# Layer zero: a separate drain schedule for the last three blocks, with the idle hidden-layer PSUM banks lent to the gate and up products

A Trainium2 kernel in raw Bass, reviewed for correctness before it was run.

## The reference

~~~python
import numpy as np
import jax
import jax.numpy as jnp
def _softmax(x, axis=-1):
    return jax.nn.softmax(x, axis=axis)
def _gelu(x):
    return jax.nn.gelu(x, approximate=True)
def _silu(x):
    return jax.nn.silu(x)
def _sigmoid(x):
    return jax.nn.sigmoid(x)
def _layernorm(x, axis=-1, eps=1e-05):
    m = jnp.mean(x, axis=axis, keepdims=True)
    v = jnp.var(x, axis=axis, keepdims=True)
    return (x - m) / jnp.sqrt(v + eps)
def _scatter_add(tgt, idx, src, axis=0):
    return tgt.at[idx].add(src)
def _segment_sum(src, seg, n):
    return jax.ops.segment_sum(src, seg, n)
kernel_name = 'mk_adaln_ffn_d2_seqx_r8_bc1cfe'
def setup_inputs(seed: int=0):
    np.random.seed(seed)
    _w = jnp.asarray
    def _rec_inputs():
        import jax
        import jax.numpy as jnp
        _rk = jax.random.key(seed)
        x = -7.109e-05 + 0.9999 * jax.random.normal(jax.random.fold_in(_rk, 1), (128, 32, 128), jnp.float32)
        _lenS = 32 - jax.random.randint(jax.random.fold_in(_rk, 7), (128,), 0, max(1, 32 // 4) + 1, jnp.int32)
        _lenS2 = 32 - jax.random.randint(jax.random.fold_in(_rk, 8), (128,), 0, max(1, 32 // 4) + 1, jnp.int32)
        itok_B_0_8 = jax.random.randint(jax.random.fold_in(_rk, 11), (128,), 0, 9, jnp.int32)
        itok_B_0_2 = jax.random.randint(jax.random.fold_in(_rk, 12), (128,), 0, 3, jnp.int32)
        return (x, itok_B_0_8, itok_B_0_2)
    x, itok_B_0_8, itok_B_0_2 = _rec_inputs()
    def _L0_cond_setup():
        import jax, jax.numpy as jnp
        import numpy as np
        LN_EPS = 1e-05
        key = jax.random.key(seed)
        ks = jax.random.split(key, 8)
        B, S, H, A, L = (32, 256, 128, 32, 10)
        return {'hidden_states': jax.random.normal(ks[0], (B, S, H), dtype=jnp.float32), 'language_ids': jax.random.randint(ks[1], (B,), 0, L, dtype=jnp.int64), 'W1': jax.random.normal(ks[2], (L, H, A), dtype=jnp.float32) * (1.0 / np.sqrt(H)), 'b1': jnp.zeros((L, A), dtype=jnp.float32), 'W2': jax.random.normal(ks[3], (L, A, H), dtype=jnp.float32) * (1.0 / np.sqrt(A)), 'b2': jnp.zeros((L, H), dtype=jnp.float32), 'gamma': jnp.ones((L, H), dtype=jnp.float32), 'beta': jnp.zeros((L, H), dtype=jnp.float32)}
    _L0_cond_all = _L0_cond_setup()
    _L0_cond_in = {k: v for k, v in _L0_cond_all.items() if k in ('W1', 'b1', 'W2', 'b2', 'gamma', 'beta')}
    del _L0_cond_all
    def _L0_ffn_setup():
        import jax, jax.numpy as jnp
        import numpy as np
        HIDDEN = 128
        INNER = 512
        def _weight_quant(w):
            scale = 1.0 / jnp.clip(jnp.mean(jnp.abs(w)), 1e-05)
            wq = jnp.clip(jnp.round(w * scale), -1.0, 1.0) / scale
            return w + jax.lax.stop_gradient(wq - w)
        def _act_quant(x):
            scale = 127.0 / jnp.clip(jnp.max(jnp.abs(x), axis=-1, keepdims=True), 1e-05)
            xq = jnp.clip(jnp.round(x * scale), -128.0, 127.0) / scale
            return x + jax.lax.stop_gradient(xq - x)
        def _bitlinear(x, w):
            return jnp.einsum('bsi,oi->bso', _act_quant(x), _weight_quant(w))
        key = jax.random.key(seed)
        k0, k1, k2, k3 = jax.random.split(key, 4)
        x = jax.random.normal(k0, (4, 256, HIDDEN), dtype=jnp.float32)
        w_gate = jax.random.normal(k1, (INNER, HIDDEN), dtype=jnp.float32) / np.sqrt(HIDDEN)
        w_up = jax.random.normal(k2, (INNER, HIDDEN), dtype=jnp.float32) / np.sqrt(HIDDEN)
        w_down = jax.random.normal(k3, (HIDDEN, INNER), dtype=jnp.float32) / np.sqrt(INNER)
        return {'x': x, 'w_gate': w_gate, 'w_up': w_up, 'w_down': w_down}
    _L0_ffn_all = _L0_ffn_setup()
    _L0_ffn_in = {k: v for k, v in _L0_ffn_all.items() if k in ('w_gate', 'w_up', 'w_down')}
    del _L0_ffn_all
    def _L1_cond_setup():
        import jax, jax.numpy as jnp
        import numpy as np
        B, S, D, F, E = (8, 256, 128, 512, 5)
        def _dense(x, wi_, wo_):
            return jax.nn.relu(x @ wi_) @ wo_
        key = jax.random.key(seed)
        ks = jax.random.split(key, 9)
        sc = 0.02
        return {'hidden_states': jax.random.normal(ks[0], (B, S, D), jnp.float32), 'type_label': jax.random.randint(ks[1], (B,), 0, E, jnp.int32), 'wi': jax.random.normal(ks[2], (E, D, F), jnp.float32) * sc, 'wo': jax.random.normal(ks[3], (E, F, D), jnp.float32) * sc, 'swi': jax.random.normal(ks[4], (2, D, F), jnp.float32) * sc, 'swo': jax.random.normal(ks[5], (2, F, D), jnp.float32) * sc, 'g1': jax.random.normal(ks[6], (3 * D, D), jnp.float32) * sc, 'g2': jax.random.normal(ks[7], (D, 3), jnp.float32) * sc}
    _L1_cond_all = _L1_cond_setup()
    _L1_cond_in = {k: v for k, v in _L1_cond_all.items() if k in ('wi', 'wo', 'swi', 'swo', 'g1', 'g2')}
    del _L1_cond_all
    def _L1_ffn_setup():
        import jax, jax.numpy as jnp
        import numpy as np
        D = 128
        H = 16
        DK = D // H
        E = 8
        DFF = 4 * D
        TOPK = 2
        EPS = 1e-05
        def _layernorm(x, g, b):
            m = jnp.mean(x, axis=-1, keepdims=True)
            v = jnp.mean(jnp.square(x - m), axis=-1, keepdims=True)
            return (x - m) * jax.lax.rsqrt(v + EPS) * g + b
        key = jax.random.key(seed)
        ks = jax.random.split(key, 16)
        s_in = 1.0 / np.sqrt(D)
        s_ff = 1.0 / np.sqrt(DFF)
        return {'x': jax.random.normal(ks[0], (2, 256, D), dtype=jnp.float32), 'ln1_g': jnp.ones((D,), jnp.float32), 'ln1_b': jnp.zeros((D,), jnp.float32), 'w_qkv': jax.random.normal(ks[1], (D, 3 * D), jnp.float32) * s_in, 'b_qkv': jnp.zeros((3 * D,), jnp.float32), 'w_o': jax.random.normal(ks[2], (D, D), jnp.float32) * s_in, 'b_o': jnp.zeros((D,), jnp.float32), 'ln2_g': jnp.ones((D,), jnp.float32), 'ln2_b': jnp.zeros((D,), jnp.float32), 'gate_w': jax.random.normal(ks[3], (D, E), jnp.float32) * s_in, 'gate_b': jnp.zeros((E,), jnp.float32), 'W1': jax.random.normal(ks[4], (E, D, DFF), jnp.float32) * s_in, 'b1': jnp.zeros((E, DFF), jnp.float32), 'W2': jax.random.normal(ks[5], (E, DFF, D), jnp.float32) * s_ff, 'b2': jnp.zeros((E, D), jnp.float32)}
    _L1_ffn_all = _L1_ffn_setup()
    _L1_ffn_in = {k: v for k, v in _L1_ffn_all.items() if k in ('ln1_g', 'ln1_b', 'w_qkv', 'b_qkv', 'w_o', 'b_o', 'ln2_g', 'ln2_b', 'gate_w', 'gate_b', 'W1', 'b1', 'W2', 'b2')}
    del _L1_ffn_all
    return {'x': x, 'itok_B_0_8': itok_B_0_8, 'itok_B_0_2': itok_B_0_2, 'L0_cond_W1': _L0_cond_in['W1'], 'L0_cond_b1': _L0_cond_in['b1'], 'L0_cond_W2': _L0_cond_in['W2'], 'L0_cond_b2': _L0_cond_in['b2'], 'L0_cond_gamma': _L0_cond_in['gamma'], 'L0_cond_beta': _L0_cond_in['beta'], 'L0_ffn_w_gate': _L0_ffn_in['w_gate'], 'L0_ffn_w_up': _L0_ffn_in['w_up'], 'L0_ffn_w_down': _L0_ffn_in['w_down'], 'L1_cond_wi': _L1_cond_in['wi'], 'L1_cond_wo': _L1_cond_in['wo'], 'L1_cond_swi': _L1_cond_in['swi'], 'L1_cond_swo': _L1_cond_in['swo'], 'L1_cond_g1': _L1_cond_in['g1'], 'L1_cond_g2': _L1_cond_in['g2'], 'L1_ffn_ln1_g': _L1_ffn_in['ln1_g'], 'L1_ffn_ln1_b': _L1_ffn_in['ln1_b'], 'L1_ffn_w_qkv': _L1_ffn_in['w_qkv'], 'L1_ffn_b_qkv': _L1_ffn_in['b_qkv'], 'L1_ffn_w_o': _L1_ffn_in['w_o'], 'L1_ffn_b_o': _L1_ffn_in['b_o'], 'L1_ffn_ln2_g': _L1_ffn_in['ln2_g'], 'L1_ffn_ln2_b': _L1_ffn_in['ln2_b'], 'L1_ffn_gate_w': _L1_ffn_in['gate_w'], 'L1_ffn_gate_b': _L1_ffn_in['gate_b'], 'L1_ffn_W1': _L1_ffn_in['W1'], 'L1_ffn_b1': _L1_ffn_in['b1'], 'L1_ffn_W2': _L1_ffn_in['W2'], 'L1_ffn_b2': _L1_ffn_in['b2']}
def reference(x, itok_B_0_8, itok_B_0_2, L0_cond_W1, L0_cond_b1, L0_cond_W2, L0_cond_b2, L0_cond_gamma, L0_cond_beta, L0_ffn_w_gate, L0_ffn_w_up, L0_ffn_w_down, L1_cond_wi, L1_cond_wo, L1_cond_swi, L1_cond_swo, L1_cond_g1, L1_cond_g2, L1_ffn_ln1_g, L1_ffn_ln1_b, L1_ffn_w_qkv, L1_ffn_b_qkv, L1_ffn_w_o, L1_ffn_b_o, L1_ffn_ln2_g, L1_ffn_ln2_b, L1_ffn_gate_w, L1_ffn_gate_b, L1_ffn_W1, L1_ffn_b1, L1_ffn_W2, L1_ffn_b2):
    import jax
    import jax.numpy as jnp
    def _L0_cond_ref(hidden_states, language_ids, W1, b1, W2, b2, gamma, beta):
        import jax, jax.numpy as jnp
        import numpy as np
        LN_EPS = 1e-05
        w1 = W1[language_ids]
        w2 = W2[language_ids]
        h = jnp.einsum('bsh,bha->bsa', hidden_states, w1) + b1[language_ids][:, None, :]
        h = jax.nn.relu(h)
        adapted = jnp.einsum('bsa,bah->bsh', h, w2) + b2[language_ids][:, None, :]
        x = hidden_states + adapted
        mean = jnp.mean(x, axis=-1, keepdims=True)
        var = jnp.mean(jnp.square(x - mean), axis=-1, keepdims=True)
        normed = (x - mean) * jax.lax.rsqrt(var + LN_EPS)
        return normed * gamma[language_ids][:, None, :] + beta[language_ids][:, None, :]
    def _L0_ffn_ref(x, w_gate, w_up, w_down):
        import jax, jax.numpy as jnp
        import numpy as np
        HIDDEN = 128
        INNER = 512
        def _weight_quant(w):
            scale = 1.0 / jnp.clip(jnp.mean(jnp.abs(w)), 1e-05)
            wq = jnp.clip(jnp.round(w * scale), -1.0, 1.0) / scale
            return w + jax.lax.stop_gradient(wq - w)
        def _act_quant(x):
            scale = 127.0 / jnp.clip(jnp.max(jnp.abs(x), axis=-1, keepdims=True), 1e-05)
            xq = jnp.clip(jnp.round(x * scale), -128.0, 127.0) / scale
            return x + jax.lax.stop_gradient(xq - x)
        def _bitlinear(x, w):
            return jnp.einsum('bsi,oi->bso', _act_quant(x), _weight_quant(w))
        gate = jax.nn.silu(_bitlinear(x, w_gate))
        up = _bitlinear(x, w_up)
        return _bitlinear(gate * up, w_down)
    def _L1_cond_ref(hidden_states, type_label, wi, wo, swi, swo, g1, g2):
        import jax, jax.numpy as jnp
        import numpy as np
        B, S, D, F, E = (8, 256, 128, 512, 5)
        def _dense(x, wi_, wo_):
            return jax.nn.relu(x @ wi_) @ wo_
        x = hidden_states
        s0 = _dense(x, swi[0], swo[0])
        s1 = _dense(x, swi[1], swo[1])
        wi_sel = wi[type_label]
        wo_sel = wo[type_label]
        h = jax.nn.relu(jnp.einsum('bsd,bdf->bsf', x, wi_sel))
        eo = jnp.einsum('bsf,bfd->bsd', h, wo_sel)
        gate_in = jnp.concatenate([eo[:, 0], s0[:, 0], s1[:, 0]], axis=-1)
        w = jax.nn.softmax(jax.nn.relu(gate_in @ g1) @ g2, axis=-1)
        w = w[:, :, None, None]
        return eo * w[:, 0] + s0 * w[:, 1] + s1 * w[:, 2]
    def _L1_ffn_ref(x, ln1_g, ln1_b, w_qkv, b_qkv, w_o, b_o, ln2_g, ln2_b, gate_w, gate_b, W1, b1, W2, b2):
        import jax, jax.numpy as jnp
        import numpy as np
        D = 128
        H = 16
        DK = D // H
        E = 8
        DFF = 4 * D
        TOPK = 2
        EPS = 1e-05
        def _layernorm(x, g, b):
            m = jnp.mean(x, axis=-1, keepdims=True)
            v = jnp.mean(jnp.square(x - m), axis=-1, keepdims=True)
            return (x - m) * jax.lax.rsqrt(v + EPS) * g + b
        B, S, _ = x.shape
        h = _layernorm(x, ln1_g, ln1_b)
        qkv = h @ w_qkv + b_qkv
        q, k, v = jnp.split(qkv, 3, axis=-1)
        q = q.reshape(B, S, H, DK)
        k = k.reshape(B, S, H, DK)
        v = v.reshape(B, S, H, DK)
        scores = jnp.einsum('bqhd,bkhd->bhqk', q, k) / np.sqrt(DK)
        attn = jax.nn.softmax(scores, axis=-1)
        o = jnp.einsum('bhqk,bkhd->bqhd', attn, v).reshape(B, S, D)
        x = x + o @ w_o + b_o
        h = _layernorm(x, ln2_g, ln2_b).reshape(B * S, D)
        logits = h @ gate_w + gate_b
        topv, topi = jax.lax.top_k(logits, TOPK)
        gw = jax.nn.softmax(topv, axis=-1)
        ew = jnp.sum(jax.nn.one_hot(topi, E, dtype=h.dtype) * gw[..., None], axis=1)
        hid = jax.nn.relu(jnp.einsum('td,edf->etf', h, W1) + b1[:, None, :])
        out_e = jnp.einsum('etf,efd->etd', hid, W2) + b2[:, None, :]
        moe = jnp.einsum('etd,te->td', out_e, ew)
        return x + moe.reshape(B, S, D)
    x = x + _L0_ffn_ref(_L0_cond_ref(x, itok_B_0_8, L0_cond_W1, L0_cond_b1, L0_cond_W2, L0_cond_b2, L0_cond_gamma, L0_cond_beta), L0_ffn_w_gate, L0_ffn_w_up, L0_ffn_w_down)
    x = x + _L1_ffn_ref(_L1_cond_ref(x, itok_B_0_2, L1_cond_wi, L1_cond_wo, L1_cond_swi, L1_cond_swo, L1_cond_g1, L1_cond_g2), L1_ffn_ln1_g, L1_ffn_ln1_b, L1_ffn_w_qkv, L1_ffn_b_qkv, L1_ffn_w_o, L1_ffn_b_o, L1_ffn_ln2_g, L1_ffn_ln2_b, L1_ffn_gate_w, L1_ffn_gate_b, L1_ffn_W1, L1_ffn_b1, L1_ffn_W2, L1_ffn_b2)
    return x
_drawn_inputs = setup_inputs
def setup_inputs(seed=0):
    import zlib
    import numpy as np
    out = dict(_drawn_inputs(seed))
    spreads = {'L0_cond_b1': (0.0, 0.445),
     'L0_cond_b2': (0.0, 0.329),
     'L0_cond_gamma': (1.0, 0.2),
     'L0_cond_beta': (0.0, 0.293),
     'L1_ffn_ln1_g': (1.0, 0.2),
     'L1_ffn_ln1_b': (0.0, 0.1),
     'L1_ffn_b_qkv': (0.0, 0.1),
     'L1_ffn_b_o': (0.0, 0.1),
     'L1_ffn_ln2_g': (1.0, 0.2),
     'L1_ffn_ln2_b': (0.0, 0.1),
     'L1_ffn_gate_b': (0.0, 0.1),
     'L1_ffn_b1': (0.0, 0.1),
     'L1_ffn_b2': (0.0, 0.1)}
    factors = {'L1_cond_g1': 8.0, 'L1_cond_g2': 8.0}
    for name, (base, spread) in spreads.items():
        noise = np.random.default_rng([zlib.crc32(name.encode()), seed]).standard_normal(out[name].shape)
        drawn = base * np.exp(spread * noise) if base else spread * noise
        out[name] = jnp.asarray(drawn.astype(out[name].dtype))
    for name, factor in factors.items():
        out[name] = (out[name] * factor).astype(out[name].dtype)
    return out
~~~

## The kernel before

This version passed the check below.

Parts that the change does not touch are left out, as marked.

~~~python
from collections import namedtuple
from contextlib import ExitStack
import numpy as np
import concourse.bass as bass
from concourse import mybir
F32 = mybir.dt.float32
F32R = mybir.dt.float32r
BF16 = mybir.dt.bfloat16
I32 = mybir.dt.int32
ALU = mybir.AluOpType
ACT = mybir.ActivationFunctionType
AX = mybir.AxisListType.X
P = 128
B, S, D = 128, 32, 128
T = B * S
LANG, AD = 10, 32
LA = LANG * AD
INNER = 512
TYPES, NSH = 5, 2
H, DK = 16, 8
E = 8
FF = 512
KF = FF // P
SB = 4
NB = S // SB
W = SB * D
BT = P // S
TT = (B + TYPES * (BT - 1)) // BT
TILE_UNROLL = 6
TT += -TT % TILE_UNROLL
ET = (2 * T + E * (P - 1)) // P
XR = 12
ET += -ET % XR
AB = 4
AT = (2 * AB * SB * P - E * (P - 1)) // P
AT -= AT % XR
EB = ET - AT
ROWS = E * T + E * P
RW = D + 2
ZW = 8 * RW
RB = 3
TAG = 2
TAG_ROWS = XR * P
CB = (TYPES + NSH) * 2 * KF
B_WO = TYPES * KF
B_SWI = 2 * TYPES * KF
B_SWO = B_SWI + NSH * KF
MB = 2 * E * KF
M_W2 = E * KF
CHB = 8
MAGIC = 1.5 * 2.0 ** 23
OFF = -1.0e30
EPS = 1e-5
HG = H // 4
GW = D // HG
NT = T // P
LO = 32
# ... lines 58 to 60 left out
def adaln_ffn_moe_kernel(nc, a, out):
    ctx = ExitStack()
    def sb(name, shape, dt=F32, stack=None):
        return (stack or ctx).enter_context(nc.sbuf_tensor(name, shape, dt))
    def pb(name, shape, dt=F32, stack=None):
        return (stack or ctx).enter_context(nc.psum_tensor(name, shape, dt))
    def sem(name, stack=None):
        if name in kept:
            return kept[name]
        handle = sems[-1].enter_context(nc.semaphore(name))
# ... lines 71 to 77 left out
    with ctx:
        kept = {"b_sent": ctx.enter_context(nc.semaphore("b_sent"))}
# ... lines 80 to 91 left out
        x1_dram = nc.dram_tensor("x1_dram", (T, D), F32, kind="Internal").ap()
        xs_dram = nc.dram_tensor("xs_dram", (TT * P, D), F32, kind="Internal").ap()
        eo_dram = nc.dram_tensor("eo_dram", (TT * P, D), F32, kind="Internal").ap()
        v_dram = nc.dram_tensor("v_dram", (T, D), F32, kind="Internal").ap()
        rows_dram = nc.dram_tensor("rows_dram", (ROWS, RW), F32, kind="Internal").ap()
        y_dram = nc.dram_tensor("y_dram", (2 * T + XR * P, D), F32, kind="Internal").ap()
# ... lines 98 to 133 left out
        with ExitStack() as cond:
# ... lines 135 to 141 left out
            with ExitStack() as layer0:
# ... lines 143 to 148 left out
                gb = sb("gb", [P, 2, D], stack=layer0)
                wgq = sb("wgq", [P, INNER], BF16, layer0)
                wuq = sb("wuq", [P, INNER], BF16, layer0)
                wdq = sb("wdq", [P, KF, D], BF16, layer0)
                wsc = sb("wsc", [P, 4], stack=layer0)
                KT = [(0, P), (P, P), (2 * P, LA - 2 * P)]
# ... lines 155 to 157 left out
                setup(nc, a, sb, pb, sem, x1, ident, tri, ones, hmask, low_part, type_slot, type_of_tile, xs_dram,
                      w1, w2, bias1, tab, lang1h, gb, wgq, wuq, wdq, wsc, KT, zero, x_loaded, w_loaded, rows_cleared)
                layer_zero(nc, a, sb, pb, sem, x1, ident, w1, w2, bias1, tab, lang1h, gb, KT, wgq, wuq, wdq, wsc,
                           type_slot, xs_dram, x1_dram, rows_dram, zero, cwt, cws, cwo, b1, b2, ln2, prep, x_loaded, w_loaded, rows_cleared)
            typed_experts(nc, sb, pb, sem, ident, ones, tri, hmask, low_part, type_slot, type_of_tile, x1_dram, x1t, xs_dram, eo_dram,
# ... lines 163 to 170 left out
def after(eng, signal, value):
    if not (isinstance(value, int) and value <= 0):
        eng.wait_ge(signal, value)
def rolled(eng, step, tiles, unroll, drain, tail=1, head=1):
# ... lines 175 to 186 left out
def setup(nc, a, sb, pb, sem, x1, ident, tri, ones, hmask, low_part, type_slot, type_of_tile, xs_dram,
          w1, w2, bias1, tab, lang1h, gb, wgq, wuq, wdq, wsc, KT, zero, x_loaded, w_loaded, rows_cleared):
    with ExitStack() as st:
        braw = sb("s_braw", [P, LA], stack=st)
# ... lines 191 to 222 left out
        ld_t, ld_f, ld_c = (sem(n, st) for n in ("ld_t", "ld_f", "ld_c"))
        cleared, diag, sums, means, tabs, ranks, ty1h, step, gbd = (
            sem("s_" + n, st) for n in
            ("cleared", "diag", "sums", "means", "tabs", "ranks", "ty1h", "step", "gbd"))
        C_I, C_T, C_1, C_H, C_M, C_P, C_S, C_J = np.cumsum([0, P, P, P, HG, 1, TYPES, S]).tolist()
        with nc.Block(no_gpsimd_drain=True) as block:
# ... lines 229 to 252 left out
            def _(pool):
# ... lines 254 to 257 left out
                for n, r in enumerate((0, LO)):
                    v = braw[r:r + LO, :].rearrange("p (l c) -> p l c", l=LANG)
                    pool.affine_select(out=v, in_=v, compare_op=ALU.is_equal, fill=OFF if n == 0 else 0.0, base=0,
                                       pattern=[[-1, LANG], [0, AD]], channel_multiplier=1).then_inc(diag, 1)
                    pool.wait_ge(diag, n + 1)
            @block.vector
            def _(dve):
# ... lines 265 to 313 left out
                dve.wait_ge(ld_f, 16 * 3)
                nc.vector.tensor_reduce(tot[:], ffw[:], AX, ALU.add, apply_absolute_value=True).then_inc(sums, 1)
                dve.wait_ge(means, 1)
                link(nc.vector.tensor_scalar(msc[:], ps[:, 0:3], 1.0 / (D * INNER), 1e-5, ALU.mult, ALU.max))
# ... lines 318 to 322 left out
                link(nc.vector.tensor_scalar(rnd[:], rnd[:], MAGIC - 1.0, MAGIC + 1.0, ALU.max, ALU.min))
                for n, q in enumerate((wgq[:], wuq[:], wdq[:].rearrange("p k d -> p (k d)"))):
                    link(nc.vector.tensor_scalar(q, rnd[:, n, :], MAGIC, None, ALU.subtract))
                dve.wait_ge(gbd, 1)
                link(nc.vector.tensor_copy(gb[:], ps4[:, 0:2 * D].rearrange("p (n d) -> p n d", n=2)))
            @block.tensor
            def _(pe):
                pe.wait_ge(ty1h, 1)
                nc.tensor.matmul(ps2[:, 0:TYPES], ones[:], t1h[:], start=True, stop=True)
                nc.tensor.matmul(ps3[:, 0:TYPES], tri[:], t1h[:], start=True, stop=True).then_inc(ranks, 1)
                pe.wait_ge(tabs, 1)
                nc.tensor.matmul(ps4[:, 0:2 * D], lang1h[:], tab[:, 0:2, :], start=True, stop=True).then_inc(gbd, 1)
                pe.wait_ge(sums, 1)
                nc.tensor.matmul(ps[:, 0:3], ones[:], tot[:], start=True, stop=True).then_inc(means, 1)
def layer_zero(nc, a, sb, pb, sem, x1, ident, w1, w2, bias1, tab, lang1h, gb, KT, wgq, wuq, wdq, wsc,
               type_slot, xs_dram, x1_dram, rows_dram, zero, cwt, cws, cwo, b1, b2, ln2, prep, x_loaded, w_loaded, rows_cleared):
    NK = len(KT)
    NP2 = S // 2
    FIRST, LAST = -4, NB
    with ExitStack() as st:
        slots_cleared = sem("slots_cleared", st)
        xT = sb("l_xT", [P, 2, W], stack=st)
        hid = sb("l_hid", [P, 2, 3, W], stack=st)
        aT = sb("l_aT", [P, W], stack=st)
        y = sb("l_y", [P, 2, SB, D], stack=st)
        bs = sb("l_bs", [P, SB, 6], stack=st)
        mv = sb("l_mv", [P, SB, 2], stack=st)
        ve = sb("l_ve", [P, SB], stack=st)
        rs = sb("l_rs", [P, SB], stack=st)
        half = sb("l_half", [P, SB], stack=st)
        nm = sb("l_nm", [P, SB, D], stack=st)
# ... lines 354 to 357 left out
        qs = sb("l_qs", [P, SB], stack=st)
        sg = sb("l_sg", [P, 2, SB], stack=st)
        su = sb("l_su", [P, 2, SB], stack=st)
        xq = sb("l_xq", [P, SB, D], stack=st)
        xqT = sb("l_xqT", [P, 2, W], BF16, st)
        g = sb("l_g", [P, 2, INNER], stack=st)
        m = sb("l_m", [P, 2, 2, INNER], stack=st)
# ... lines 365 to 373 left out
        turns = pb("l_turns", [P, SB, D], stack=st)
        pz = [pb(f"l_pz{n}", [P, W], stack=st) for n in range(2)]
        pa = pb("l_pa", [P, W], stack=st)
        pg = pb("l_pg", [P, INNER], stack=st)
        pu = pb("l_pu", [P, INNER], stack=st)
        pm = pb("l_pm", [P, INNER], stack=st)
        po = pb("l_po", [P, 2, D], stack=st)
        raw_loaded = sem("l_raw_loaded", st)
        sent = sem("b_sent", st)
        x1_stored, wo_loaded = sem("l_x1_stored", st), sem("l_wo_loaded", st)
        names = ("x_turned xT_made z_made hid_made a_made aT_made a_turned y_made stats mv_made ve_made rs_made "
                 "nm_made ng_made nrm_made amx_made sc_made qs_made xq_made xq_turned xqT_made g_prod u_prod g_made m_made "
                 "am_made sc2_made qs2_made mq_made m_turned mqT_made o_made x1_made parted halfed magic_made hid_padded").split()
        s_ = {n: sem("l_" + n, st) for n in names}
        (x_turned, xT_made, z_made, hid_made, a_made, aT_made, a_turned, y_made, stats, mv_made, ve_made, rs_made,
         nm_made, ng_made, nrm_made, amx_made, sc_made, qs_made, xq_made, xq_turned, xqT_made, g_prod, u_prod, g_made, m_made,
         am_made, sc2_made, qs2_made, mq_made, m_turned, mqT_made, o_made, x1_made, parted, halfed,
         magic_made, hid_padded) = (s_[n] for n in names)
        def block_ok(b):
            return 0 <= b < NB
        def pair_ok(p):
            return 0 <= p < NP2
        with nc.Block(no_gpsimd_drain=True) as block:
            @block.tensor
            def _(pe):
                turns_free = [None]
                pa_free = [None]
                def turn_x(b):
                    pe.wait_ge(x_loaded[b], 16)
                    if turns_free[0]:
                        pe.wait_ge(*turns_free[0])
                    after(pe, z_made, NK * (b - 1))
                    for u in range(SB):
                        last = nc.tensor.transpose(turns[:, u, :], x1[:, b * SB + u, :], ident[:])
                    last.then_inc(x_turned, 1)
                    turns_free[0] = (xT_made, b + 1)
                def first(b, k):
                    o, m_ = KT[k]
                    pe.wait_ge(xT_made, b + 1)
                    after(pe, hid_made, NK * b + k - 1)
                    z = pz[(NK * b + k) % 2]
                    nc.tensor.matmul(z[0:m_, :], w1[:, o:o + m_], xT[:, b % 2], start=True, stop=False)
                    nc.tensor.matmul(z[0:m_, :], bias1[:, o:o + m_], lang1h[:, None, :].to_broadcast([P, SB, B]),
                                     start=False, stop=True).then_inc(z_made, 1)
                def second(b):
                    pe.wait_ge(hid_made, NK * b + NK)
                    if pa_free[0]:
                        pe.wait_ge(*pa_free[0])
                    nc.tensor.matmul(pa[:], tab[:, 2, :], lang1h[:, None, :].to_broadcast([P, SB, B]),
                                     start=True, stop=False)
                    for k in range(NK):
                        last = nc.tensor.matmul(pa[:], w2[:, k, :], hid[:, b % 2, k, :], start=False,
                                                stop=(k == NK - 1))
                    last.then_inc(a_made, 1)
                    pa_free[0] = (aT_made, b + 1)
                def turn_back(b):
                    pe.wait_ge(aT_made, b + 1)
                    if turns_free[0]:
# ... lines 432 to 435 left out
                    turns_free[0] = (y_made, b + 1)
                def turn_rows(b):
                    pe.wait_ge(xq_made, b + 1)
                    if turns_free[0]:
                        pe.wait_ge(*turns_free[0])
                    for u in range(SB):
                        last = nc.tensor.transpose(turns[:, u, :], xq[:, u, :], ident[:])
                    last.then_inc(xq_turned, 1)
                    turns_free[0] = (xqT_made, b + 1)
                def up(p, n):
                    s = 2 * p + n
                    b, c = s // SB, slice((s % SB) * D, (s % SB + 1) * D)
                    pe.wait_ge(xqT_made, b + 1)
                    after(pe, g_made, s)
                    nc.tensor.matmul(pg[:], xqT[:, b % 2, c], wgq[:], start=True, stop=True).then_inc(g_prod, 1)
                    after(pe, m_made, s)
                    nc.tensor.matmul(pu[:], xqT[:, b % 2, c], wuq[:], start=True, stop=True).then_inc(u_prod, 1)
                def turn_inner(p):
                    for n, dst in enumerate((pm, pa)):
                        pe.wait_ge(mq_made, 2 * p + n + 1)
                        if n == 0:
                            after(pe, mqT_made, 2 * p - 1)
                        elif pa_free[0]:
                            pe.wait_ge(*pa_free[0])
                        for k in range(KF):
                            last = nc.tensor.transpose(dst[:, k * P:(k + 1) * P], mq[:, n, k * P:(k + 1) * P], ident[:])
                        last.then_inc(m_turned, 1)
                    pa_free[0] = (mqT_made, 2 * p + 2)
                def down(p):
                    pe.wait_ge(mqT_made, 2 * p + 2)
                    after(pe, x1_made, p)
                    for n in range(2):
                        for k in range(KF):
                            last = nc.tensor.matmul(po[:, n, :], mqT[:, n, k * P:(k + 1) * P], wdq[:, k, :],
                                                    start=(k == 0), stop=(k == KF - 1))
                    last.then_inc(o_made, 1)
                pe.wait_ge(w_loaded, 16 * 4)
                pe.wait_ge(hid_padded, 1)
                for i in range(FIRST, LAST + 1):
                    if block_ok(i):
                        up(2 * i, 0)
                    if block_ok(i + 2):
                        second(i + 2)
                    if block_ok(i):
                        up(2 * i, 1)
                    if block_ok(i + 2):
                        turn_back(i + 2)
                    if block_ok(i + 3):
                        first(i + 3, 0)
                    if pair_ok(2 * i - 1):
                        turn_inner(2 * i - 1)
                    if block_ok(i + 1):
                        turn_rows(i + 1)
                    if block_ok(i):
                        up(2 * i + 1, 0)
                    if block_ok(i + 3):
                        first(i + 3, 1)
                    if pair_ok(2 * i - 1):
                        down(2 * i - 1)
                    if block_ok(i):
                        up(2 * i + 1, 1)
                        turn_inner(2 * i)
                    if block_ok(i + 3):
                        first(i + 3, 2)
                    if block_ok(i + 4):
                        turn_x(i + 4)
                    if block_ok(i):
                        down(2 * i)
            @block.scalar
            def _(act):
                def turned(b):
                    act.wait_ge(x_turned, b + 1)
                    after(act, z_made, NK * (b - 1))
                    act.activation(xT[:, b % 2], turns[:].rearrange("p u d -> p (u d)"), ACT.Copy).then_inc(xT_made, 1)
                def hidden(b, k):
                    m_ = KT[k][1]
                    act.wait_ge(z_made, NK * b + k + 1)
                    after(act, a_made, b - 1)
                    act.activation(hid[0:m_, b % 2, k, :], pz[(NK * b + k) % 2][0:m_, :], ACT.Relu).then_inc(hid_made, 1)
                def sums(b):
                    act.wait_ge(a_made, b + 1)
                    after(act, a_turned, b)
                    act.activation(aT[:], pa[:], ACT.Copy).then_inc(aT_made, 1)
                def rows_turned(b):
                    act.wait_ge(xq_turned, b + 1)
                    after(act, u_prod, SB * (b - 1))
                    act.activation(xqT[:, b % 2, :], turns[:].rearrange("p u d -> p (u d)"), ACT.Copy, bias=-MAGIC)\
                       .then_inc(xqT_made, 1)
                def gate(p, n):
                    s = 2 * p + n
                    act.wait_ge(g_prod, s + 1)
                    after(act, m_made, s - 1)
                    act.activation(g[:, n, :], pg[:], ACT.Silu, scale=sg[:, (s // SB) % 2, s % SB:s % SB + 1])\
                       .then_inc(g_made, 1)
                def quantise(p):
                    act.wait_ge(qs2_made, p + 1)
                    after(act, m_turned, 2 * p)
                    for n in range(2):
                        act.activation(mq[:, n, :], m[:, p % 2, n, :], ACT.Identity, bias=magic[:],
                                       scale=qs2[:, p % 2, n:n + 1]).then_inc(mq_made, 1)
                    after(act, x1_made, p - 1)
                    act.activation(sd[:, p % 2, :], sc2[:, p % 2, :], ACT.Identity, bias=zero[:, 0:1],
                                   scale=wsc[:, 3:4]).then_inc(sd_made, 1)
                def inner_turned(p):
                    for n, src in enumerate((pm, pa)):
                        act.wait_ge(m_turned, 2 * p + n + 1)
                        if n == 0:
                            after(act, o_made, p)
                        act.activation(mqT[:, n, :], src[:], ACT.Copy, bias=-MAGIC).then_inc(mqT_made, 1)
                act.dma_start(rows_dram.rearrange("(p a r) d -> p a (r d)", p=P, r=ZW // RW),
                              zero[:, None, :].to_broadcast([P, ROWS * RW // (P * ZW), ZW])).then_inc(slots_cleared, 16)
                act.wait_ge(magic_made, 1)
                for i in range(FIRST, LAST + 1):
                    if block_ok(i):
                        gate(2 * i, 0)
                    if block_ok(i + 2):
                        sums(i + 2)
                    if block_ok(i):
                        gate(2 * i, 1)
                    if pair_ok(2 * i - 1):
                        quantise(2 * i - 1)
                    if block_ok(i + 3):
                        hidden(i + 3, 0)
                    if pair_ok(2 * i - 1):
                        inner_turned(2 * i - 1)
                    if block_ok(i):
                        gate(2 * i + 1, 0)
                    if block_ok(i + 1):
                        rows_turned(i + 1)
                    if block_ok(i + 3):
                        hidden(i + 3, 1)
                    if block_ok(i):
                        gate(2 * i + 1, 1)
                        quantise(2 * i)
                        inner_turned(2 * i)
                    if block_ok(i + 3):
                        hidden(i + 3, 2)
                    if block_ok(i + 4):
                        turned(i + 4)
                act.wait_ge(slots_cleared, 16)
            @block.vector
            def _(dve):
                def residual(b):
                    dve.wait_ge(a_turned, b + 1)
                    after(dve, nm_made, b - 1)
                    nc.vector.tensor_tensor(y[:, b % 2], turns[:], x1[:, b * SB:(b + 1) * SB, :], ALU.add).then_inc(y_made, 1)
                def statistics(b):
                    dve.wait_ge(y_made, b + 1)
                    for u in range(SB):
                        last = nc.vector.bn_stats(bs[:, u, :], y[:, b % 2, u, :])
                    last.then_inc(stats, 1)
                    dve.wait_ge(stats, b + 1)
# ... lines 588 to 592 left out
                    nc.vector.tensor_scalar(ve[:], mv[:, :, 1], EPS, None, ALU.add).then_inc(ve_made, 1)
                def rows(b):
                    dve.wait_ge(nrm_made, b + 1)
                    nc.vector.tensor_reduce(amx[:], nrm[:, b % 2], AX, ALU.max, apply_absolute_value=True).then_inc(amx_made, 1)
# ... lines 597 to 599 left out
                    nc.vector.reciprocal(qs[:], sc[:]).then_inc(qs_made, 1)
                    after(dve, g_made, SB * (b - 1))
                    nc.vector.tensor_scalar(sg[:, b % 2], sc[:], wsc[:, 0:1], 127.0, ALU.mult, ALU.mult)
                    nc.vector.tensor_scalar(su[:, b % 2], sc[:], wsc[:, 1:2], 127.0, ALU.mult, ALU.mult)
                    dve.wait_ge(qs_made, b + 1)
                    after(dve, xq_turned, b)
                    for u in range(SB):
                        last = nc.vector.tensor_scalar(xq[:, u, :], nrm[:, b % 2, u, :], qs[:, u:u + 1], MAGIC,
                                                       ALU.mult, ALU.add)
                    last.then_inc(xq_made, 1)
                def inner(p, n):
                    s = 2 * p + n
                    dve.wait_ge(g_made, s + 1)
                    dve.wait_ge(u_prod, s + 1)
                    after(dve, mq_made, 2 * (p - 1))
                    nc.vector.scalar_tensor_tensor(m[:, p % 2, n, :], pu[:], su[:, (s // SB) % 2, s % SB:s % SB + 1],
                                                   g[:, n, :], ALU.mult, ALU.mult).then_inc(m_made, 1)
                def scales(p):
                    dve.wait_ge(m_made, 2 * p + 2)
                    nc.vector.tensor_reduce(am2[:], m[:, p % 2], AX, ALU.max, apply_absolute_value=True).then_inc(am_made, 1)
                    dve.wait_ge(am_made, p + 1)
                    after(dve, sd_made, p - 1)
                    nc.vector.tensor_scalar(sc2[:, p % 2, :], am2[:], 1e-5, 1.0 / 127.0, ALU.max, ALU.mult).then_inc(sc2_made, 1)
                    dve.wait_ge(sc2_made, p + 1)
                    nc.vector.reciprocal(qs2[:, p % 2, :], sc2[:, p % 2, :]).then_inc(qs2_made, 1)
                def outer(p):
                    dve.wait_ge(o_made, p + 1)
                    dve.wait_ge(sd_made, p + 1)
                    for n in range(2):
                        v = x1[:, 2 * p + n, :]
                        last = nc.vector.scalar_tensor_tensor(v, po[:, n, :], sd[:, p % 2, n:n + 1], v, ALU.mult, ALU.add)
                    last.then_inc(x1_made, 1)
                nc.vector.memset(hid[KT[-1][1]:P, :, NK - 1, :], 0.0).then_inc(hid_padded, 1)
                nc.vector.memset(magic[:], MAGIC).then_inc(magic_made, 1)
                for i in range(FIRST, LAST + 1):
                    if block_ok(i):
                        inner(2 * i, 0)
                    if block_ok(i + 1):
                        rows(i + 1)
                    if block_ok(i + 2):
                        residual(i + 2)
                    if block_ok(i):
                        inner(2 * i, 1)
                    if block_ok(i + 2):
                        statistics(i + 2)
                    if block_ok(i):
                        scales(2 * i)
                        inner(2 * i + 1, 0)
                    if pair_ok(2 * i - 1):
                        outer(2 * i - 1)
                    if block_ok(i):
                        inner(2 * i + 1, 1)
                        scales(2 * i + 1)
                        outer(2 * i)
            @block.sync
            def _(sp):
                def store(b):
                    sp.wait_ge(x1_made, 2 * b + 2)
                    sp.dma_start(x1_dram.rearrange("(b s) d -> b s d", b=B)[:, b * SB:(b + 1) * SB, :],
                                 x1[:, b * SB:(b + 1) * SB, :]).then_inc(x1_stored, 16)
                sp.dma_start(raw[:], a["cw"][:, B_SWI:B_SWO, :]).then_inc(raw_loaded, 16)
                sp.dma_start(cwo[:], a["cw"][:, B_SWO:CB, :]).then_inc(wo_loaded, 16)
                sp.dma_start(cwt[:], a["cw"][:, 0:B_SWI, :]).then_inc(wo_loaded, 16)
                for dst, src in ((prep.wraw[:], a["w_qkv"]), (prep.lng[:], a["ln1_g"]), (prep.lnb[:], a["ln1_b"]),
                                 (prep.g1[:], a["g1"]), (prep.g2[:], a["g2"]), (prep.quad[:], a["quad"]), (prep.wo[:], a["w_o"]),
                                 (prep.bo[:], a["b_o"].to_broadcast([P, D])), (ln2[:], a["ln2c"]), (prep.gw[:], a["gate_w"]),
                                 (prep.gbias[:], a["gate_b"].to_broadcast([P, E])), (prep.c[:], a["rconsts"]),
# ... lines 667 to 678 left out
            def _(pool):
                def root(b):
                    pool.wait_ge(ve_made, b + 1)
                    after(pool, nm_made, b)
                    pool.tensor_tensor(rs[:], ve[:], half[:], ALU.pow).then_inc(rs_made, 1)
                def scale(b):
                    pool.wait_ge(rs_made, b + 1)
                    after(pool, ng_made, b)
# ... lines 687 to 712 left out
                pool.wait_ge(rows_cleared, 16)
                for i in range(FIRST, LAST + 1):
                    if block_ok(i + 2):
                        root(i + 2)
                        scale(i + 2)
                    if pair_ok(2 * i - 2):
                        scatter(2 * i - 2)
                    if 0 <= i - FIRST < NSH:
                        part(i - FIRST)
                    if pair_ok(2 * i - 1):
                        scatter(2 * i - 1)
                pool.wait_ge(sent, 16 * S)
def typed_experts(nc, sb, pb, sem, ident, ones, tri, hmask, low_part, type_slot, type_of_tile, x1_dram, x1t, xs_dram, eo_dram,
                  w1, w2, cws, cwo, b1, gbc, prep):
    U, V, R = TILE_UNROLL, 3, 3
    HF = FF // 2
    C_W, C_O, C_T = 0, E, 2 * E
    with ExitStack() as st:
# ... lines 731 to 762 left out
        with nc.Block(no_gpsimd_drain=True) as block:
# ... lines 764 to 791 left out
            def _(pe):
# ... lines 793 to 835 left out
                def first(n, t, c):
# ... lines 837 to 839 left out
                    for z, made, summed, ks in ((pa, a_made, a_summed, (0, 1)), (pc, c_made, c_summed, (2, 3))):
# ... lines 841 to 845 left out
                        last.then_inc(summed, 1)
                def second(n, t, c, place):
                    q = c % 2
                    e = weights_of(t, place)
# ... lines 850 to 861 left out
                def step(n, t, c):
# ... lines 863 to 868 left out
                    if within(t - 1, TT):
                        second(*behind(n, t, c, 1, U), c - 1)
                rolled(pe, step, TT, U, 1)
                gate_first()
# ... lines 873 to 979 left out
def layer_one(nc, a, sb, pb, sem, ident, ones, hmask, type_slot, x1t, eo_dram, v_dram, rows_dram, y_dram,
              cws, cwo, prep, expert_of_tile, row_of_tile, row_low, row_high, biases):
    SC = 1.0 / float(np.sqrt(DK))
    VW = GW + DK
    HR = 4
    NH = NSH * KF
    KH = KF // 2
    VU, VV = 8, 3
    with ExitStack() as st:
# ... lines 989 to 1060 left out
        pt_ = pb("u_turns", [P, W], stack=st)
        pz = [pb(f"u_pz{n}", [P, W], stack=st) for n in range(2)]
        py = pb("u_py", [P, W], stack=st)
        pe_, pf = (pb("u_" + n, [P, W], stack=st) for n in ("pe", "pf"))
# ... lines 1065 to 1090 left out
        C_W, C_O, C_T = 0, E, 2 * E
        FIRST, LAST = -4, NB + 6
# ... lines 1093 to 1096 left out
        def second_banks(t):
            return t >= AT and t % 2 == 1
        def on_dve(t):
            return 0 <= t < AT and t % 5 == 3
        def by_act(t):
            return sum(not on_dve(j) for j in range(t + 1))
        def by_dve(t):
            return sum(j >= AT or on_dve(j) for j in range(t + 1))
        def va(t):
            return pgh[0] if second_banks(t) else pz[0]
        def vc(t):
            return pgh[1] if second_banks(t) else pz[1]
        def vo(t):
            return pf if second_banks(t) else py
        def pv(t):
            return pt_ if second_banks(t) else pe_
        with nc.Block(no_gpsimd_drain=True) as block:
            @block.sync
            def _(sp):
# ... lines 1116 to 1125 left out
                def load_row(t):
# ... lines 1127 to 1134 left out
                    after(sp, vy_made, t - VU + 1)
                    o = sp.value_load(early_row[0:1, t:t + 1] if t < AT else row_of_tile[0:1, t - AT:t - AT + 1],
                                      min_val=0, max_val=ROWS - P)
                    sp.dma_start(vx[t % VU][:], rows_dram[bass.ds(o, P), :]).then_inc(v_loaded[t % VU], 16)
# ... lines 1139 to 1154 left out
            def _(pool):
# ... lines 1156 to 1199 left out
                def scatter_row(t):
                    pool.wait_ge(vy_made, t + 1)
                    pool.wait_ge(vto_made, t + 1)
                    pool.indirect_dma_start(y_dram, bass.IndirectOffsetOnAxis(ap=vto[t % XR][:], axis=0),
                                            vy[:, t % XR, :], None).then_inc(v_sent[t % XR], 16)
                for i in range(FIRST, NB):
                    if ok(i + 2):
                        gather(i + 2)
# ... lines 1208 to 1288 left out
            def _(pe):
                free = {}
                def claim(bank):
                    if free.get(bank):
                        pe.wait_ge(*free[bank])
                def gate(i, n):
                    if i != -1:
                        return
# ... lines 1297 to 1299 left out
                    elif n == 1:
# ... lines 1301 to 1303 left out
                        last.then_inc(g_first, 1)
                    else:
                        pe.wait_ge(gr_made, 1)
                        nc.tensor.matmul(pgh[0][:, 0:3], gr[:], g2[:], start=True, stop=True).then_inc(g_second, 1)
# ... lines 1308 to 1319 left out
                def first(i, m, k):
                    e = KF * (NSH * i + m) + k
                    pe.wait_ge(xl_made, i + 1)
                    after(pe, hh_made, e - 1)
                    z, w = pz[e % 2], m * KF + k
                    nc.tensor.matmul(z[:], cws[:, w, 0], xh[:, i % 2], start=True, stop=False)
                    nc.tensor.matmul(z[:], cws[:, w, 0], xl[:, i % 2], start=False, stop=False)
                    nc.tensor.matmul(z[:], cws[:, w, 1], xh[:, i % 2], start=False, stop=True).then_inc(z_made, 1)
                def second(i, m, k):
                    e = NH * i + KF * m + k
                    pe.wait_ge(hh_made, e + 1)
                    if k == 0:
                        claim("y")
                        free["y"] = (c_made, i + 1) if m else (mid_made, i + 1)
                    for u in range(SB):
                        last = nc.tensor.matmul(py[:, u * D:(u + 1) * D], hh[:, e % HR, u * P:(u + 1) * P], cwo[:, m * KF + k],
                                                start=(k == 0 and u == 0), stop=(k == KF - 1 and u == SB - 1))
                    last.then_inc(s_made, 1)
                def turn_normed(i):
# ... lines 1339 to 1435 left out
                def turn_row(t):
                    if t == 0:
                        pe.wait_ge(dealt, 1)
                    bank = "turns" if second_banks(t) else "e"
                    pe.wait_ge(v_loaded[t % VU], 16 * (t // VU) + 16)
                    claim(bank)
# ... lines 1442 to 1662 left out
            def _(act):
                def gate(i, n):
                    if i != -1:
                        return
# ... lines 1667 to 1680 left out
                def hidden(i, m, k):
                    e = NH * i + KF * m + k
                    act.wait_ge(z_made, e + 1)
                    after(act, s_made, e - HR + 1)
                    act.activation(hh[:, e % HR], pz[e % 2][:], ACT.Relu).then_inc(hh_made, 1)
                def normed(i):
                    act.wait_ge(n_turned, i + 1)
# ... lines 1688 to 1699 left out
                def exps(i, g):
                    e = HG * i + g
                    act.wait_ge(sub_made, e + 1)
                    after(act, p_turned, e - 1)
                    act.activation(p[:, e % 2], sm[:, e % 2], ACT.Exp, scale=SC).then_inc(p_made, 1)
                def probs(i, g):
                    e = HG * i + g
# ... lines 1707 to 1731 left out
                def gained_row(t):
                    act.wait_ge(v_turned, t + 1)
                    multiplied(t - 2)
                    act.activation(vxT[:, t % 2], pv(t)[:, 0:P], ACT.Identity, bias=gbc[:, 1:2], scale=gbc[:, 0:1]).then_inc(vxT_made, 1)
                def hold_row(t):
                    if t == 0:
# ... lines 1738 to 1907 left out
            def _(dve):
# ... lines 1909 to 1982 left out
                def divided(i, h):
# ... lines 1984 to 1994 left out
                    last.then_inc(o_made, 1)
                def residual(i):
                    dve.wait_ge(projected, i + 1)
                    dve.wait_ge(cb_made, i + 1)
# ... lines 1999 to 2013 left out
                def normalise2(i):
# ... lines 2015 to 2019 left out
                    last.then_inc(row_made, 1)
                def gate(i):
                    dve.wait_ge(summed, i + 1)
                    nc.vector.tensor_tensor(lb[:], pf[:, 0:SB * E].rearrange("p (u e) -> p u e", e=E),
# ... lines 2024 to 2348 left out
def constants():
    p = np.arange(P)
    f = np.float32
    parts = [np.eye(P, dtype=f), (p[:, None] < p[None, :]).astype(f), np.ones((P, P), f),
             ((p[:, None] // DK) % HG == np.arange(HG)[None, :]).astype(f), (p[:, None] % LO).astype(f),
             np.tile(np.arange(TYPES, dtype=f), (P, 1)), np.tile(np.arange(S, dtype=f), (P, 1)),
             np.tile(BT * np.arange(TT, dtype=f), (P, 1))]
    return np.ascontiguousarray(np.concatenate(parts, axis=1))
def route_constants():
    f = np.float32
    parts = [E - np.arange(E, dtype=f), T * np.arange(E, dtype=f), P * np.arange(ET, dtype=f)]
    return np.ascontiguousarray(np.tile(np.concatenate(parts), (P, 1)))
# ... lines 2361 to 2412 left out
def kernel(**inputs):
# ... lines 2414 to 2417 left out
    a = {n[3:]: nc.dram_tensor(n, v.shape, mybir.dt.from_np(v.dtype), kind="ExternalInput").ap()
         for n, v in arrays.items()}
    out = nc.dram_tensor("out_dram", (B, S, D), F32, kind="ExternalOutput").ap()
# ... lines 2421 to 2424 left out
~~~

## The change

Once the last adapter hidden products have been read, the two `pz` banks have no more work in this layer. The change stops the steady loop at block `TAIL` = 5 and writes out the remaining steps by hand on TensorE, ScalarE and VectorE. Odd steps from there on put their gate and up products in `pz[0]` and `pz[1]`, so a step's matmuls need wait only for the step two before them. Turn, down and residual work is reordered by pair, so TensorE runs one pair ahead of the quantisation.

~~~diff
--- before.py
+++ after.py
@@ -337,9 +337,10 @@
 def layer_zero(nc, a, sb, pb, sem, x1, ident, w1, w2, bias1, tab, lang1h, gb, KT, wgq, wuq, wdq, wsc,
                type_slot, xs_dram, x1_dram, rows_dram, zero, cwt, cws, cwo, b1, b2, ln2, prep, x_loaded, w_loaded, rows_cleared):
     NK = len(KT)
     NP2 = S // 2
-    FIRST, LAST = -4, NB
+    FIRST, LAST, TAIL = -4, NB, NB - 3
+    TAIL_STEP = SB * TAIL
     with ExitStack() as st:
         slots_cleared = sem("slots_cleared", st)
         xT = sb("l_xT", [P, 2, W], stack=st)
         hid = sb("l_hid", [P, 2, 3, W], stack=st)
@@ -392,8 +393,16 @@
         def block_ok(b):
             return 0 <= b < NB
         def pair_ok(p):
             return 0 <= p < NP2
+        def spare(s):
+            return s >= TAIL_STEP and s % 2 == 1
+        def gate_bank(s):
+            return pz[0] if spare(s) else pg
+        def up_bank(s):
+            return pz[1] if spare(s) else pu
+        def before(s):
+            return s - 1 if s > TAIL_STEP else s
         with nc.Block(no_gpsimd_drain=True) as block:
             @block.tensor
             def _(pe):
                 turns_free = [None]
@@ -445,12 +454,14 @@
                 def up(p, n):
                     s = 2 * p + n
                     b, c = s // SB, slice((s % SB) * D, (s % SB + 1) * D)
                     pe.wait_ge(xqT_made, b + 1)
-                    after(pe, g_made, s)
-                    nc.tensor.matmul(pg[:], xqT[:, b % 2, c], wgq[:], start=True, stop=True).then_inc(g_prod, 1)
-                    after(pe, m_made, s)
-                    nc.tensor.matmul(pu[:], xqT[:, b % 2, c], wuq[:], start=True, stop=True).then_inc(u_prod, 1)
+                    if s == TAIL_STEP + 1:
+                        pe.wait_ge(hid_made, NK * NB)
+                    after(pe, g_made, before(s))
+                    nc.tensor.matmul(gate_bank(s)[:], xqT[:, b % 2, c], wgq[:], start=True, stop=True).then_inc(g_prod, 1)
+                    after(pe, m_made, before(s))
+                    nc.tensor.matmul(up_bank(s)[:], xqT[:, b % 2, c], wuq[:], start=True, stop=True).then_inc(u_prod, 1)
                 def turn_inner(p):
                     for n, dst in enumerate((pm, pa)):
                         pe.wait_ge(mq_made, 2 * p + n + 1)
                         if n == 0:
@@ -470,9 +481,9 @@
                                                     start=(k == 0), stop=(k == KF - 1))
                     last.then_inc(o_made, 1)
                 pe.wait_ge(w_loaded, 16 * 4)
                 pe.wait_ge(hid_padded, 1)
-                for i in range(FIRST, LAST + 1):
+                for i in range(FIRST, TAIL):
                     if block_ok(i):
                         up(2 * i, 0)
                     if block_ok(i + 2):
                         second(i + 2)
@@ -500,8 +511,22 @@
                     if block_ok(i + 4):
                         turn_x(i + 4)
                     if block_ok(i):
                         down(2 * i)
+                up(2 * TAIL, 0)
+                second(NB - 1)
+                up(2 * TAIL, 1)
+                turn_back(NB - 1)
+                for q in range(2 * TAIL, NP2):
+                    turn_inner(q - 1)
+                    if q % 2 == 0 and q // 2 + 1 < NB:
+                        turn_rows(q // 2 + 1)
+                    if q + 1 < NP2:
+                        up(q + 1, 0)
+                        up(q + 1, 1)
+                    down(q - 1)
+                turn_inner(NP2 - 1)
+                down(NP2 - 1)
             @block.scalar
             def _(act):
                 def turned(b):
                     act.wait_ge(x_turned, b + 1)
@@ -524,9 +549,9 @@
                 def gate(p, n):
                     s = 2 * p + n
                     act.wait_ge(g_prod, s + 1)
                     after(act, m_made, s - 1)
-                    act.activation(g[:, n, :], pg[:], ACT.Silu, scale=sg[:, (s // SB) % 2, s % SB:s % SB + 1])\
+                    act.activation(g[:, n, :], gate_bank(s)[:], ACT.Silu, scale=sg[:, (s // SB) % 2, s % SB:s % SB + 1])\
                        .then_inc(g_made, 1)
                 def quantise(p):
                     act.wait_ge(qs2_made, p + 1)
                     after(act, m_turned, 2 * p)
@@ -544,9 +569,9 @@
                         act.activation(mqT[:, n, :], src[:], ACT.Copy, bias=-MAGIC).then_inc(mqT_made, 1)
                 act.dma_start(rows_dram.rearrange("(p a r) d -> p a (r d)", p=P, r=ZW // RW),
                               zero[:, None, :].to_broadcast([P, ROWS * RW // (P * ZW), ZW])).then_inc(slots_cleared, 16)
                 act.wait_ge(magic_made, 1)
-                for i in range(FIRST, LAST + 1):
+                for i in range(FIRST, TAIL):
                     if block_ok(i):
                         gate(2 * i, 0)
                     if block_ok(i + 2):
                         sums(i + 2)
@@ -571,8 +596,22 @@
                     if block_ok(i + 3):
                         hidden(i + 3, 2)
                     if block_ok(i + 4):
                         turned(i + 4)
+                gate(2 * TAIL, 0)
+                sums(NB - 1)
+                gate(2 * TAIL, 1)
+                for q in range(2 * TAIL, NP2):
+                    quantise(q - 1)
+                    inner_turned(q - 1)
+                    if q + 1 < NP2:
+                        gate(q + 1, 0)
+                    if q % 2 == 0 and q // 2 + 1 < NB:
+                        rows_turned(q // 2 + 1)
+                    if q + 1 < NP2:
+                        gate(q + 1, 1)
+                quantise(NP2 - 1)
+                inner_turned(NP2 - 1)
                 act.wait_ge(slots_cleared, 16)
             @block.vector
             def _(dve):
                 def residual(b):
@@ -611,9 +650,9 @@
                     s = 2 * p + n
                     dve.wait_ge(g_made, s + 1)
                     dve.wait_ge(u_prod, s + 1)
                     after(dve, mq_made, 2 * (p - 1))
-                    nc.vector.scalar_tensor_tensor(m[:, p % 2, n, :], pu[:], su[:, (s // SB) % 2, s % SB:s % SB + 1],
+                    nc.vector.scalar_tensor_tensor(m[:, p % 2, n, :], up_bank(s)[:], su[:, (s // SB) % 2, s % SB:s % SB + 1],
                                                    g[:, n, :], ALU.mult, ALU.mult).then_inc(m_made, 1)
                 def scales(p):
                     dve.wait_ge(m_made, 2 * p + 2)
                     nc.vector.tensor_reduce(am2[:], m[:, p % 2], AX, ALU.max, apply_absolute_value=True).then_inc(am_made, 1)
@@ -630,9 +669,9 @@
                         last = nc.vector.scalar_tensor_tensor(v, po[:, n, :], sd[:, p % 2, n:n + 1], v, ALU.mult, ALU.add)
                     last.then_inc(x1_made, 1)
                 nc.vector.memset(hid[KT[-1][1]:P, :, NK - 1, :], 0.0).then_inc(hid_padded, 1)
                 nc.vector.memset(magic[:], MAGIC).then_inc(magic_made, 1)
-                for i in range(FIRST, LAST + 1):
+                for i in range(FIRST, TAIL):
                     if block_ok(i):
                         inner(2 * i, 0)
                     if block_ok(i + 1):
                         rows(i + 1)
@@ -650,8 +689,22 @@
                     if block_ok(i):
                         inner(2 * i + 1, 1)
                         scales(2 * i + 1)
                         outer(2 * i)
+                for q in range(2 * TAIL, NP2):
+                    inner(q, 0)
+                    if q > 2 * TAIL:
+                        outer(q - 2)
+                    if q % 2 == 0 and q // 2 + 1 < NB:
+                        rows(q // 2 + 1)
+                    if q == 2 * TAIL:
+                        residual(NB - 1)
+                    inner(q, 1)
+                    if q == 2 * TAIL:
+                        statistics(NB - 1)
+                    scales(q)
+                outer(NP2 - 2)
+                outer(NP2 - 1)
             @block.sync
             def _(sp):
                 def store(b):
                     sp.wait_ge(x1_made, 2 * b + 2)
~~~

## The check

The check is the build for the chip, then a run in the instruction-level simulator with its race detector on. The run must end, and the outputs must be finite and agree with the reference within bounds. The ways it can end:

A. it passes
B. a data race: two accesses to the same memory (SBUF, PSUM or DRAM) that nothing orders, a PSUM bank conflict among them
C. a semaphore race: a wait that different increments can meet, or an increment or clear that is not ordered with a wait and can change what the wait sees
D. deadlock or hang: instructions wait on each other for ever, whether the build finds the cycle, the simulator stops, or the run times out
E. NaN or inf turns up in an output or on the way
F. wrong values: finite, but they differ from the reference by more than the check allows
G. a read of memory that was never written or still holds another tile's data, or an access out of bounds
H. the build refuses the kernel: no space, an operand or instruction that the hardware rules do not allow, or a check of the builder such as low-precision accumulation
I. the chip stops the program with an error

## The review, before the run

The numbers are NB = 8, NP2 = 16, NK = 3, TAIL = 5 and TAIL_STEP = 20. Steps are s = 2p + n, from 0 to 31.

**Borrowed banks.**
- `pz` was written by `first` and read by `hidden` on ScalarE. The first borrower is s = 21.
- `if s == TAIL_STEP + 1: pe.wait_ge(hid_made, NK * NB)` waits for 24, the total count of `hid_made`. Every `hidden` read is therefore over, and every `first` precedes it on TensorE.
- From s = 22 on, a bank's previous user is s-2. Its readers raise `g_made` and `m_made` to s-1, which is what `before(s)` asks.
- At s = 20 `before` still returns 20, which is right because step 19 also used `pg` and `pu`.
- At s = 21 the value 20 says nothing about `pz`, but the `hid_made` wait covers it.
- Readers use the same `gate_bank(s)` and `up_bank(s)` behind `g_prod` and `u_prod` at s+1. Shapes agree, since W = INNER = 512, and each product starts with `start=True`.

**Coverage.**
- TensorE: the loop ends at i = 4 with up to pair 9 and `turn_inner` and `down` to pair 8. The tail gives up 10 to 15 and turn/down 9 to 15. `turn_rows` 6 and 7 come at q = 10 and 12, before up(12) and up(14).
- ScalarE: gates 10 to 15, quantise and `inner_turned` 9 to 15, `sums(7)`, `rows_turned` 6 and 7.
- VectorE: inner and scales 10 to 15, outer 9 to 15, rows 6 and 7, `residual(7)`, `statistics(7)`.
- GpSimd still runs to `LAST`. Nothing is missing or doubled.

**Buffers that leaned on the stricter waits.**
- `g`: `gate` waits for `m_made` s-1, so inner(s-2) has read it.
- `sg`: rows(7) waits for `g_made` 24, after block 5's gates. `su` is read and written on VectorE, with `scales(11)` waiting for `m_made` 24 before rows(7).
- `xqT`: `rows_turned(7)` waits for `u_prod` 24.
- `m`: inner(q) waits for `mq_made` 2(q-1). `mq` waits for `m_turned` 2p, and `mqT` for `o_made` p.
- `sc2` and `qs2` wait for `sd_made` p-1. `sd` waits for `x1_made` p-1, and `po` for `x1_made` p.
- `pa`: second(7) waits for `mqT_made` 18. turn_inner(9) waits for `aT_made` 8, and later ones for `mqT_made` 2p.
- `turns`: turn_back(7) waits for `xqT_made` 6. turn_rows(6) waits for `y_made` 8, and turn_rows(7) for `xqT_made` 7.

**Deadlock, the place that deserves the least trust.** Three hand-written orders must agree.
- q = 10: turn_inner(9) needs quantise(9), which follows gate(10,1), whose product precedes turn_back(7) on TensorE. turn_rows(6) needs rows(6) and residual(7), which need only inner(10,0) and turn_back(7). ScalarE puts gate(11,0) before rows_turned(6), while TensorE puts turn_rows(6) before up(11,0). Both proceed, since up(11,0) needs only `g_made` and `m_made` 21.
- up(11,1) needs `m_made` 22, which inner(10,1) gives after residual(7).
- q = 11: down(10) needs `x1_made` 10 from outer(9), whose down(9) is already issued. up(12,1) needs inner(11,1), behind that same outer(9).
- q = 12: rows(7) sits behind outer(10), whose down(10) ended q = 11. statistics(7) ran at q = 10, so GpSimd can root and scale block 7; the scatters ahead of them need only `x1_made` 8.
- q = 13 and 14 repeat this. up(15,1) needs `m_made` 30, behind outer(12), whose down(12) was issued at q = 13.
- End: down(14) needs outer(13), which follows inner(15,0). quantise(15) needs scales(15). down(15) needs outer(14), which needs down(14). There is no cycle.

**Semaphores and numerics.** Each semaphore in the changed code keeps one incrementing engine and rises monotonically. The arithmetic for each step is unchanged; only banks and order differ. PSUM still holds eight one-bank tensors. The elided GpSimd and statistics lines are unchanged, and their visible pattern waits on earlier blocks.

Chances: A 0.91, B 0.03, C 0.01, D 0.03, E 0.003, F 0.01, G 0.003, H 0.003, I 0.001.

Forecast: A

## The result

The version passed the check. It also gave the right result on a Trainium2 chip.

## Which parts matter

Each of these was run through the same check:

- the change without its part at lines 474 to 504 (from `for i in range(FIRST, LAST + 1):`) of the kernel before: passed the check

## Why

The version passed the check and gave the right result on the chip. The change stands on three things: the lent banks, the relaxed waits, and hand-written orders that agree across three engines.

**Lending the `pz` banks.** The first borrower is step 21, `up(10, 1)`. `pz` must have no `first` still to come and no `hidden` still reading. The steady loop ends with i = 4, whose `first(i + 3, 2)` is the last `first`, for block 7. The last `hidden` makes `hid_made` 24, and `pe.wait_ge(hid_made, NK * NB)` asks for 24.

That line is not the only guard. `second(NB - 1)` stands ahead of `up(2 * TAIL, 1)` on TensorE and waits for `NK * b + NK`, which is also 24. The old TensorE loop has the same order. By reading, the explicit wait is redundant here.

Lowering only `TAIL_STEP` to 16 would break this (not run). `up(8, 1)` would then stop for `hid_made` 24 in trip i = 4. The `first` calls of block 7 stand after it on TensorE, so the wait could never be met.

**The relaxed waits.** `return s - 1 if s > TAIL_STEP else s` fits two alternating pairs of banks: step 22 reuses `pg` and `pu` after step 20. Step 20 follows step 19 in the same banks, so it must wait for 20. With `>=` (not run), step 20 would wait only for 19. `turn_inner(8)` waits for `quantise(8)`, which follows `gate(9, 1)` on ScalarE, so `pg` would still be covered. Nothing else on TensorE's path there waits for `inner(9, 1)`, so the up matmul of step 20 could overwrite `pu` under that read.

The writer and both readers select through `gate_bank(s)` and `up_bank(s)`. A reader left on `pg` or `pu` would have taken another step's product at odd steps from 21 on.

**The order across engines.** At q = 11 TensorE runs `up(12, 1)` before `down(10)`. That second product waits for `m_made` 24, which `inner(11, 1)` supplies. On VectorE, `outer(9)` stands before `inner(11, 1)`. It needs `down(9)`, issued at q = 10, so the chain ends.

Written as `outer(q - 1)` it would close a cycle (not run). On TensorE `up(12, 1)` precedes `down(10)`, and on VectorE `outer(10)` precedes `inner(11, 1)`. `up(12, 1)` would wait for `inner(11, 1)`, which is held behind `outer(10)`, which waits for `down(10)`.

**What the runs decide.** The change without its TensorE schedule, lines 474 to 504, also passed. The lent banks and the new ScalarE and VectorE orders therefore work with the old TensorE loop too. The new TensorE order is not needed for a pass.

**What stays open.** No run removes the `hid_made` wait, alters `before`, or restores the old ScalarE or VectorE loop. Whether each is needed rests on reading. No timing is shown, so whether the tail became faster is not settled.

## On a chip

The Trainium skill's page "PSUM — Partial Sum Buffer" says that the hardware does not stall when two engines touch one bank and quadrant at once, but raises an error while data goes wrong. Here a Trainium2 run is reported with the right result, and the waits in the code order every lent bank whatever the speeds. Nothing shown tells how many chip runs were made.

## The review in hindsight

The forecast was right. The step that decided it was the walk through the three orders, above all "up(12,1) needs inner(11,1), behind that same outer(9)". Paired with the remark that the needed `down` had already been issued, it shows why VectorE may lag by two pairs but not by one.

There is one omission in the account of the lent banks. The review says of step 21, rightly, that "the `hid_made` wait covers it" but names no other guard. `second(NB - 1)` comes earlier on TensorE and already waits `pe.wait_ge(hid_made, NK * b + NK)`, which is 24 for block 7. The conclusion stands, but a reader could take a redundant line for an essential one.

"PSUM still holds eight one-bank tensors" counts `po`, whose data, `[P, 2, D]` in float32, fill half a bank. The change allocates nothing, so this has no effect.

The review did not ask whether the new ScalarE and VectorE orders would also fit the old TensorE loop. The run with that part left out shows that they do.

## What to carry to other kernels

When an idle bank is lent to another use, find the old use's last write and last read, then count the wait at the first borrower; look also for an earlier wait on the same engine that already gives that value. When a bank is doubled from some step on, check the first step of the new rule by itself, because its predecessor may still have used the old bank. When loops on several engines are rewritten by hand, take each operation that moved ahead of another and follow its waits through the other engines' orders until they reach something already issued.
